# A change to a kernel

A Trainium2 kernel in Tile. Each change is traced through the code before it is run; then its result is given, and at the end why.

## The inputs

From the reference program:

~~~python
kernel_name = 'mk_conv_preact_d2_conv_nhwc64_970ad4'
~~~

The reference program's inputs, by name, type and shape:

~~~text
x: float32 [1, 512, 512, 64]
L0_conv_src_mask: int32 [1, 512]
L0_conv_norm_scale: float32 [64]
L0_conv_norm_bias: float32 [64]
L0_conv_Wl: float32 [64, 128]
L0_conv_bl: float32 [128]
L0_conv_Wr: float32 [64, 128]
L0_conv_br: float32 [128]
L0_conv_Wlg: float32 [64, 128]
L0_conv_blg: float32 [128]
L0_conv_Wrg: float32 [64, 128]
L0_conv_brg: float32 [128]
L0_conv_Wog: float32 [64, 128]
L0_conv_bog: float32 [128]
L0_conv_out_norm_scale: float32 [128]
L0_conv_out_norm_bias: float32 [128]
L0_conv_Wo: float32 [128, 64]
L0_conv_bo: float32 [64]
L1_conv_src_mask: int32 [1, 512]
L1_conv_norm_scale: float32 [64]
L1_conv_norm_bias: float32 [64]
L1_conv_Wl: float32 [64, 128]
L1_conv_bl: float32 [128]
L1_conv_Wr: float32 [64, 128]
L1_conv_br: float32 [128]
L1_conv_Wlg: float32 [64, 128]
L1_conv_blg: float32 [128]
L1_conv_Wrg: float32 [64, 128]
L1_conv_brg: float32 [128]
L1_conv_Wog: float32 [64, 128]
L1_conv_bog: float32 [128]
L1_conv_out_norm_scale: float32 [128]
L1_conv_out_norm_bias: float32 [128]
L1_conv_Wo: float32 [128, 64]
L1_conv_bo: float32 [64]
~~~

## The kernel

This version passes the check below.

~~~python
from contextlib import ExitStack
import concourse.bass as bass
import concourse.tile as tile
from concourse import mybir
from concourse._compat import with_exitstack
from concourse.masks import make_identity
F32 = mybir.dt.float32
I32 = mybir.dt.int32
AF = mybir.ActivationFunctionType
ALU = mybir.AluOpType
AX = mybir.AxisListType
PSUM = bass.MemoryType.PSUM
DRAM = bass.MemoryType.DRAM
P = 128
WIN = 4
NEAR = 2 * WIN + 1
S = 64
R4 = 4
JC = 128
JW = 24
JU = 8
NU = JC // JU
SUB = 4
LATE = 4
STEP = P - 2 * WIN
AW = S + 3 * WIN
HB = 8
HA = 8
NA = 4
NB = 32
GN_EPS = 1e-5
LN_EPS = 1e-6
_NAMES = [
    "src_mask", "norm_scale", "norm_bias", "Wl", "bl", "Wr", "br", "Wlg", "blg", "Wrg", "brg",
    "Wog", "bog", "out_norm_scale", "out_norm_bias", "Wo", "bo",
]
def col(v: bass.AP) -> bass.AP:
    return v.rearrange("(p o) -> p o", o=1)
def row(v: bass.AP) -> bass.AP:
    return v.rearrange("(o n) -> o n", o=1)
def mid(v: bass.AP, n: int) -> bass.AP:
    p, c = v.shape
    return v.unsqueeze(1).broadcast_to([p, n, c])
def last(v: bass.AP, n: int) -> bass.AP:
    p, c = v.shape
    return v.unsqueeze(2).broadcast_to([p, c, n])
class Chunk:
    def __init__(self, c: int, n: int):
        per = n // JC
        whole = (n // STEP) * per
        self.c, self.odd = c, c % 2
        self.b, cc = divmod(c, per) if c < whole else (n // STEP, 0)
        self.row = STEP * self.b
        self.tail = c == whole
        rows = n - self.row
        self.place = (JC - JW) * self.odd
        if self.tail:
            self.groups = [(self.row, JC * q) for q in range(P // rows)]
            spans = [(q * rows // R4, WIN // R4, rows // R4) for q in range(P // rows)]
        else:
            self.groups = [(self.row + 32 * r, JC * cc) for r in range(4)]
            spans = [(0, WIN // R4 if self.b else 0, (P - WIN) // R4)]
        self.rows = rows if self.tail else P
        self.wide = R4 * sum(hi - lo for _, lo, hi in spans)
        self.at = self.place + (JC - self.wide) * self.odd
        subs = [(k + self.odd) % SUB for k in range(SUB)]
        self.subs = subs
        self.steps = [(s, g) for s in subs for g in range(4)]
        if self.odd:
            self.steps[-4:] = [(0, g) for g in (3, 2, 0, 1)]
        self.units, col = [], self.at
        for q, (base, lo, hi) in enumerate(spans):
            i = lo
            while i < hi:
                ni = 1 if col % JU or i + 1 == hi else 2
                self.units.append((col, ni, base + i, R4 * i, q if self.tail else cc))
                col += ni * R4
                i += ni
        first = self.place + (JC - JW if not self.odd else 0)
        def turn(u):
            if self.tail:
                return 0
            if not self.odd:
                return 0 if u[1] == 1 else 1 if u[0] >= first else 2
            return 3 if JC <= u[0] < JC + JU else 0
        self.units.sort(key=lambda u: (turn(u), u[0]))
@with_exitstack
def tile_two_banded_layers(
    ctx: ExitStack,
    tc: tile.TileContext,
    x: bass.AP,
    layers: list,
    out: bass.AP,
):
    nc = tc.nc
    _, L, _, D = x.shape
    H = layers[0]["Wl"].shape[1]
    x, out = x[0], out[0]
    G = D // 2
    chunks = [Chunk(c, L) for c in range(L // STEP * (L // JC) + 1)]
    n_blocks = chunks[-1].b + 1
    const = ctx.enter_context(tc.tile_pool(name="const", bufs=1))
    sm = ctx.enter_context(tc.tile_pool(name="sm", bufs=2))
    dram = ctx.enter_context(tc.tile_pool(name="dram", bufs=1, space=DRAM))
    ps2 = ctx.enter_context(tc.tile_pool(name="ps2", bufs=2, space=PSUM))
    first = ctx.enter_context(ExitStack())
    ps = first.enter_context(tc.tile_pool(name="ps", bufs=3, space=PSUM))
    psa = first.enter_context(tc.tile_pool(name="psa", bufs=1, space=PSUM))
    mid_x = dram.tile([L, L, D], F32, name="mid_x")
    left_of = dram.tile([n_blocks, P, H * AW], F32, name="left_of")
    ident = const.tile([P, P], F32, name="ident")
    make_identity(nc, ident)
    same = const.tile([P, D], F32, name="same")
    nc.vector.tensor_tensor(same, ident[:, :D], ident[:, D:], ALU.add)
    pair = const.tile([P, G], F32, name="pair")
    nc.vector.tensor_reduce(pair, same.rearrange("p (g t) -> p g t", t=2), AX.X, ALU.add)
    nc.vector.tensor_scalar(
        same.rearrange("p (g t) -> p g t", t=2), last(pair, 2), 1.0 / (2.0 * L * L), None, ALU.mult
    )
    def one_bank():
        return ps.tile([P, 512], F32, tag="ps", name="bank")
    def two_banks():
        return ps2.tile([P, 1024], F32, tag="ps2", name="banks")
    def rsqrt(o: bass.AP, v: bass.AP, vec=nc.vector, e=nc.vector):
        p, n = v.shape
        t, u = (
            sm.tile([P, 3 * NB], F32, tag=f"rsqrt{i}", name="rsqrt", bufs=1)[:p, :n]
            for i in range(2)
        )
        vec.tensor_scalar(
            o.bitcast(I32), v.bitcast(I32), -0.5, float(0x5F3759DF), ALU.mult, ALU.add
        )
        e.tensor_tensor(t, o, o, ALU.mult)
        e.tensor_tensor(t, t, v, ALU.mult)
        e.tensor_scalar(u, t, -10.0 / 3.0, None, ALU.add)
        e.tensor_tensor(t, t, u, ALU.mult)
        e.tensor_scalar(t, t, 5.0, None, ALU.add)
        e.tensor_tensor(o, o, t, ALU.mult)
        e.tensor_tensor(t, o, o, ALU.mult)
        e.tensor_tensor(t, t, v, ALU.mult)
        e.tensor_scalar(t, t, -27.0 / 1024.0, 0.5625, ALU.mult, ALU.add)
        e.tensor_tensor(o, o, t, ALU.mult)
    PARTS = (
        ("right", 2 * H), ("left", 2 * H), ("gate", H), ("Wo", D), ("ob", 1), ("add", 2 * D),
        ("m", L // JC), ("m2", L // JC), ("near", NEAR * R4),
    )
    n_pack = sum(n for _, n in PARTS)
    def views(pack: bass.AP) -> dict:
        r, at = {}, 0
        for nm, n in PARTS:
            r[nm] = pack[:, at : at + n]
            at += n
        return r
    def runs(n0: int, n1: int):
        n = n0
        while n < n1:
            r, k = divmod(n, NEAR)
            m = min(NEAR - k, n1 - n)
            yield n - n0, r, k, m
            n += m
    def strided(v: bass.AP, at: int, *dims) -> bass.AP:
        return bass.AP(tensor=v.tensor, offset=v.offset + at, ap=[list(d) for d in dims])
    def fetch_layer(i: int, w: dict, tmp) -> dict:
        def new(nm: str, shape: list, dt=F32):
            f[nm] = tmp.tile(shape, dt, name=f"{nm}_{i}")
            return f[nm]
        f = {}
        load = nc.scalar.dma_start
        new("raw", [P, 5 * H])
        new("ns", [P, 1])
        new("nb", [P, 1])
        for e in range(2):
            part = slice(e * D, (e + 1) * D)
            for n, nm in enumerate(("r", "rg", "l", "lg", "og")):
                load(f["raw"][part, n * H : (n + 1) * H], w[f"W{nm}"])
            load(f["ns"][part], col(w["norm_scale"]))
            load(f["nb"][part], col(w["norm_bias"]))
        new("brow", [1, 5 * H])
        for n, nm in enumerate(("r", "rg", "l", "lg", "og")):
            load(f["brow"][:, n * H : (n + 1) * H], row(w[f"b{nm}"]))
        load(new("osc", [H, 1]), col(w["out_norm_scale"]))
        load(new("obr", [H, 1]), col(w["out_norm_bias"]))
        load(new("wo", [H, D]), w["Wo"])
        load(new("bo", [1, D]), row(w["bo"]))
        load(new("mi", [1, L], I32), w["src_mask"])
        load(new("mq", [P, R4], I32), w["src_mask"][0].rearrange("(q r) -> q r", r=R4))
        nc.gpsimd.memset(new("ci", [P, R4, NEAR], I32), 0)
        load(f["ci"][1 : P - 1], strided(w["src_mask"], R4 - WIN, (R4, P - 2), (1, R4), (1, NEAR)))
        m = w["src_mask"]
        for r in range(R4):
            load(f["ci"][:1, r, WIN - r :], m[:, : NEAR - WIN + r])
            load(f["ci"][P - 1 :, r, : NEAR - 1 - r], m[:, L - NEAR + 1 + r :])
        return f
    def solve_layer(i: int, f: dict, r: dict, tmp, half: bass.AP):
        raw, brow = f["raw"], f["brow"]
        nc.vector.tensor_scalar(brow, brow, 1.0 / D, None, ALU.mult)
        hb = tmp.tile([P, P], F32, tag="hb", name=f"hb{i}")
        nc.vector.tensor_scalar(hb, half, f["nb"], None, ALU.mult)
        aug = tmp.tile([P, 5 * H], F32, tag="aug", name=f"aug{i}")
        nc.vector.tensor_scalar(aug, raw, f["ns"], None, ALU.mult)
        for nm, lo, hi in (("right", 0, 2), ("left", 2, 4), ("gate", 4, 5)):
            lo, hi = lo * H, hi * H
            pm = one_bank()[:, : hi - lo]
            nc.tensor.matmul(pm, lhsT=half, rhs=aug[:, lo:hi], start=True, stop=True)
            pb = one_bank()[:, : hi - lo]
            nc.tensor.matmul(pb, lhsT=hb, rhs=raw[:, lo:hi], start=True, stop=False)
            nc.tensor.matmul(pb, lhsT=ones_row, rhs=brow[:, lo:hi], start=False, stop=True)
            nc.vector.tensor_tensor(r[nm], aug[:, lo:hi], pm, ALU.subtract)
            nc.vector.tensor_tensor(r[nm], r[nm], pb, ALU.add)
        osc = f["osc"]
        tiny = tmp.tile([H, 1], F32, tag="tiny", name=f"tiny{i}")
        nc.vector.tensor_tensor(tiny, osc, osc, ALU.mult)
        nc.vector.tensor_scalar(tiny, tiny, 1e-37, None, ALU.is_lt)
        keep_os = tmp.tile([H, 1], F32, tag="keep_os", name=f"keep_os{i}")
        nc.vector.tensor_scalar(keep_os, tiny, -1.0, 1.0, ALU.mult, ALU.add)
        nc.vector.tensor_tensor(osc, osc, keep_os, ALU.mult)
        nc.vector.tensor_scalar(tiny, tiny, 1e-18, None, ALU.mult)
        nc.vector.tensor_tensor(osc, osc, tiny, ALU.add)
        inv = tmp.tile([H, 1], F32, tag="inv", name=f"inv{i}")
        nc.vector.reciprocal(inv, osc)
        nc.vector.tensor_tensor(r["ob"], f["obr"], inv, ALU.mult)
        nc.vector.tensor_scalar(r["Wo"], f["wo"], osc, None, ALU.mult)
        pb = one_bank()
        nc.tensor.matmul(pb[:, :D], lhsT=ones_row, rhs=f["bo"], start=True, stop=True)
        add = r["add"].rearrange("p (t c) -> p t c", c=D)
        nc.vector.tensor_copy(add[:, 0, :], pb[:, :D])
        mf = tmp.tile([1, L], F32, tag="mf", name=f"mf{i}")
        nc.vector.tensor_copy(mf, f["mi"])
        pm = one_bank()
        mt = tmp.tile([1, L], F32, tag="mt", name=f"mt{i}")
        nc.vector.tensor_copy(
            mt.rearrange("o (n t k) -> o n t k", t=2, k=2),
            mf.rearrange("o (n k t) -> o n t k", t=2, k=2),
        )
        for q in range(L // JC):
            nc.tensor.matmul(
                pm[:, q : q + 1], lhsT=mt[:, q * JC : (q + 1) * JC], rhs=ones_row[:, :1],
                start=True, stop=True,
            )
        nc.vector.tensor_copy(r["m"], pm[:, : L // JC])
        nc.vector.tensor_tensor(r["m2"], r["m"], r["m"], ALU.mult)
        nc.vector.tensor_scalar(r["m2"], r["m2"], 1.0 / H, None, ALU.mult)
        nc.vector.tensor_copy(r["near"].rearrange("p (r k) -> p r k", k=NEAR), f["ci"])
        mq = tmp.tile([P, R4], F32, tag="mqf", name=f"mqf{i}")
        nc.vector.tensor_copy(mq, f["mq"])
        nc.vector.tensor_tensor(mq, mq, mq, ALU.mult)
        near = r["near"].rearrange("p (r k) -> p r k", k=NEAR)
        nc.vector.tensor_tensor(near, near, last(mq, NEAR), ALU.mult)
    def shifted(i: int, r: dict, tmp):
        add = r["add"].rearrange("p (t c) -> p t c", c=D)
        if i == 0:
            bias = tmp.tile([P, G], F32, name="bias")
            nc.vector.tensor_reduce(
                bias, add[:, 0, :].rearrange("p (g t) -> p g t", t=2), AX.X, ALU.add
            )
            nc.vector.scalar_tensor_tensor(bias, bias, 0.5, total, ALU.mult, ALU.add)
            spread(shift, bias)
        op = ALU.add if i else ALU.subtract
        nc.vector.tensor_tensor(add[:, 0, :], add[:, 0, :], shift, op)
        nc.vector.tensor_copy(add[:, 1, :], add[:, 0, :])
    def spread(o: bass.AP, v: bass.AP):
        nc.vector.tensor_copy(o.rearrange("p (g t) -> p g t", t=2), last(v, 2))
    ga = const.tile([P, D], F32, name="ga")
    gb = const.tile([P, D], F32, name="gb")
    def group_affine(mean: bass.AP, var: bass.AP, pool):
        ve = pool.tile([P, D], F32, name="g_ve")
        nc.vector.tensor_scalar(ve, var, GN_EPS, None, ALU.add)
        rsqrt(ga, ve)
        nc.vector.scalar_tensor_tensor(gb, mean, -1.0, ga, ALU.mult, ALU.mult)
    def input_stats(meanwhile):
        flat = x.rearrange("h w c -> (h w) c").rearrange("(p n) c -> p n c", p=P)
        per = L * L // P
        nt = min(128, per)
        n_t = per // nt
        with tc.tile_pool(name="gnx", bufs=3) as gx, tc.tile_pool(name="gns", bufs=1) as gs:
            st = gs.tile([P, G, n_t, 6], F32, name="gn_st")
            for t in range(n_t):
                xt = gx.tile([P, nt, D], F32, name="gn_x")
                en.sync.dma_start(xt, flat[:, t * nt : (t + 1) * nt, :])
                for g in range(G):
                    en.vector.bn_stats(st[:, g, t, :], xt[:, :, 2 * g : 2 * g + 2])
                meanwhile(t)
            parts = st.rearrange("p g t (s k) -> p g (t s) k", k=3)
            nm = 2 * n_t
            mean = gs.tile([P, G], F32, name="gn_mean")
            own = gs.tile([P, G], F32, name="gn_own")
            between = gs.tile([P, G], F32, name="gn_between")
            off = gs.tile([P, G, nm], F32, name="gn_off")
            nc.vector.tensor_reduce(mean, parts[:, :, :, 1], AX.X, ALU.add)
            nc.vector.tensor_scalar(mean, mean, 1.0 / nm, None, ALU.mult)
            nc.vector.tensor_tensor(off, parts[:, :, :, 1], last(mean, nm), ALU.subtract)
            nc.vector.tensor_reduce(own, parts[:, :, :, 2], AX.X, ALU.add)
            nc.vector.tensor_tensor(off, off, off, ALU.mult)
            nc.vector.tensor_reduce(between, off, AX.X, ALU.add)
            nc.vector.scalar_tensor_tensor(own, own, 1.0 / nt, between, ALU.mult, ALU.add)
            pm = one_bank()
            nc.tensor.matmul(pm[:, :G], lhsT=all_ones, rhs=mean, start=True, stop=True)
            tot = total
            nc.vector.tensor_scalar(tot, pm[:, :G], 1.0 / P, None, ALU.mult)
            dev = gs.tile([P, G], F32, name="gn_dev")
            nc.vector.tensor_tensor(dev, mean, tot, ALU.subtract)
            nc.vector.tensor_tensor(dev, dev, dev, ALU.mult)
            nc.vector.scalar_tensor_tensor(dev, own, 1.0 / nm, dev, ALU.mult, ALU.add)
            pv = one_bank()
            nc.tensor.matmul(pv[:, :G], lhsT=all_ones, rhs=dev, start=True, stop=True)
            var = gs.tile([P, G], F32, name="gn_var")
            nc.vector.tensor_scalar(var, pv[:, :G], 1.0 / P, None, ALU.mult)
            mc = gs.tile([P, D], F32, name="gn_mc")
            vc = gs.tile([P, D], F32, name="gn_vc")
            spread(mc, tot)
            spread(vc, var)
            group_affine(mc, vc, gs)
    pack = const.tile([P, n_pack], F32, name="pack")
    spare = dram.tile([P, n_pack], F32, name="spare")
    w = views(pack)
    class InOrder:
        def __init__(self, engine):
            self.engine = engine
        def __getattr__(self, name: str):
            f = getattr(self.engine, name)
            return lambda *a, **k: tc.keep_in_program_order(f(*a, **k))
    class en:
        tensor, vector, scalar, gpsimd, sync = map(
            InOrder, (nc.tensor, nc.vector, nc.scalar, nc.gpsimd, nc.sync)
        )
    zp = ctx.enter_context(tc.tile_pool(name="zp", bufs=12))
    class Unit:
        def __init__(self, at: int, group: tuple = None, s: int = 0, r: int = 0, near=None):
            self.at, self.group, self.s, self.r, self.near = at, group, s, r, near
    def load(src: bass.AP, u: Unit):
        u.z = zp.tile([P, JU, D], F32, tag="z", name="z")
        if u.near is None:
            i, j = u.group
            en.sync.dma_start(
                u.z.rearrange("p j c -> p (j c)"),
                strided(
                    src, (i * L + j + 32 * u.s) * D, (L * D, 32), (JU * D, 4), (1, JU * D)
                ),
            )
            return
        spans = [(0, u.near, u.near + JU)]
        if u.near + JU > NEAR * R4:
            spans = [(o, u.near, u.near + R4) for o in range(0, JU, R4)]
        for o0, n0, n1 in spans:
            for o, r, k, m in runs(n0, n1):
                z = u.z[:, o0 + o : o0 + o + m, :].rearrange("q m c -> q (m c)")
                at, q0, q1 = r * (L + 1) + k - WIN, 0, P
                pieces = []
                if r == 0 and k < WIN:
                    q0, g = 1, min(m, WIN - k)
                    pieces = [(0, 0, g, 0), (0, g, m, at + g)]
                if r == R4 - 1 and k + m > WIN + 1:
                    q1, g = P - 1, max(0, WIN + 1 - k)
                    end = (P - 1) * R4 * (L + 1) + at
                    pieces = [(P - 1, 0, g, end), (P - 1, g, m, L * L - m)]
                en.sync.dma_start(
                    z[q0:q1],
                    strided(
                        src, (q0 * R4 * (L + 1) + at) * D, (R4 * (L + 1) * D, q1 - q0), (1, m * D)
                    ),
                )
                for q, g0, g1, a in pieces:
                    if g0 < g1:
                        en.sync.dma_start(
                            z[q : q + 1, g0 * D : g1 * D],
                            strided(src, a * D, (D, 1), (1, (g1 - g0) * D)),
                        )
    def affine(u: Unit, engine):
        engine.tensor_tensor(u.z, u.z, mid(ga, JU), ALU.mult)
        engine.tensor_tensor(u.z, u.z, mid(gb, JU), ALU.add)
    def inner_stats(u: Unit, st: bass.AP, k: int):
        en.vector.bn_stats(st[:, k, :], u.z[:, 2 * k : 2 * k + 2, :].rearrange("p t c -> p c t"))
    def inner_norm(u: Unit):
        z = u.z.rearrange("p (k t) c -> p k t c", t=2)
        m = u.mean.unsqueeze(3).broadcast_to([P, JU // 2, 2, D])
        en.gpsimd.tensor_tensor(z, z, m, ALU.subtract)
        en.gpsimd.tensor_tensor(u.z, u.z, last(u.rs, D), ALU.mult)
    def transposed(u: Unit):
        if u.near is None and u.at > NU:
            u.pt = [two_banks().rearrange("c (n x) -> c n x", n=2)[:, :, : JU // 2 * S]]
            halves = [u.pt[0][:, n] for n in range(2)]
        else:
            halves = [one_bank()[:, : JU // 2 * S] for n in range(2)]
            u.pt = [h.unsqueeze(1) for h in halves]
        for k in range(JU // 2):
            for n in range(2):
                part = slice(n * S, (n + 1) * S)
                o = halves[n][:, k * S : (k + 1) * S]
                if u.near is None:
                    o = halves[n].rearrange("c (i k g) -> c k i g", i=16, k=4)[:, k]
                en.tensor.transpose(
                    o, u.z[part, 2 * k : 2 * k + 2, :].rearrange("p j c -> p (j c)"),
                    ident[part, part],
                )
    def kept(u: Unit):
        if u.near is None:
            if u.r == 0:
                zT[u.at // 4] = ztp.tile([P, 4, 512], F32, tag="zT", name="zT")
            u.t = zT[u.at // 4][:, u.r]
            to = u.t.rearrange("c (n x) -> c n x", n=2)
        else:
            u.t = ztg.tile([P, 512], F32, tag="zg", name="zn")
            to = u.t.rearrange("c (k n p) -> c n k p", n=2, p=S)
        for n, pt in enumerate(u.pt):
            v = pt if u.near is None else pt.rearrange("c n (k p) -> c n k p", p=S)
            en.scalar.activation(to[:, n : n + pt.shape[1]], v, AF.Identity, bias=1.0)
        if u.near is None:
            en.sync.dma_start(later[u.at // NU][:, u.s, u.r * 512 : (u.r + 1) * 512], u.t)
    def projected(of, q: int, w: bass.AP):
        pr = two_banks().rearrange("p (e k h) -> p e k h", e=2, k=2)
        for k in range(2):
            for e in range(2):
                part = slice(e * D, (e + 1) * D)
                en.tensor.matmul(
                    pr[:, e, k, :], lhsT=of(part, 2 * q + k), rhs=w[part], start=True, stop=True
                )
        return pr
    class Right:
        def __init__(self, n: int, g: int, at: int):
            self.n, self.g, self.at = n, g, at
    def right(u: Right, q: int, w: dict):
        t = zT[u.n].rearrange("c r (i k g) -> c k g (r i)", k=4, g=4)
        pr = projected(lambda part, k: t[part, k, u.g], q, w["right"])
        pr = pr.rearrange("p e k h -> p (e k) h")
        sg = wk.tile([P, 4, H], F32, tag="sg", name="sg", bufs=2)
        en.scalar.activation(sg, pr[:, :, H:], AF.Sigmoid)
        en.vector.tensor_tensor(
            RO[:, :, u.at + 4 * q : u.at + 4 * q + 4, :],
            pr[:, :, :H].rearrange("p j (h t) -> p h j t", t=2),
            sg.rearrange("p j (h t) -> p h j t", t=2), ALU.mult,
        )
    def left(u: Unit, q: int, w: dict):
        n0 = u.near + 4 * q
        pr = projected(
            lambda part, k: u.t[part].rearrange("c (k p) -> c k p", p=P)[:, k], q, w["left"]
        )
        sg = wk.tile([P, 4, H], F32, tag="sg", name="sg", bufs=2)
        en.scalar.activation(sg, pr.rearrange("p e k h -> p (e k) h")[:, :, H:], AF.Sigmoid)
        sg = sg.rearrange("p (e k) h -> p e k h", e=2)
        near = w["near"][:, n0 : n0 + 4].rearrange("p (k e) -> p e k", e=2).unsqueeze(3)
        en.gpsimd.tensor_tensor(sg, sg, near.broadcast_to([P, 2, 2, H]), ALU.mult)
        side = RO[:, :, JC + 32 : JC + 32 + NEAR * R4 // 2 * 2, :].rearrange("p h j t -> p h (j t)")
        side = side.rearrange("p h (t n) -> p h t n", t=2)
        for e in range(2):
            en.vector.tensor_tensor(
                side[:, :, :, n0 + e : n0 + 4 : 2].rearrange("p h t k -> p k h t"),
                pr[:, e, :, :H].rearrange("p k (h t) -> p k h t", t=2),
                sg[:, e].rearrange("p k (h t) -> p k h t", t=2), ALU.mult,
            )
        for r in range(R4):
            if not n0 < NEAR * (r + 1) <= n0 + 4:
                continue
            for q0, nq, row, a in spots:
                for t in range(2):
                    en.sync.dma_start(
                        strided(
                            left_of, ((row + r) * H + t) * AW + a + r,
                            (R4 * H * AW + R4, nq), (2 * AW, H // 2), (1, NEAR),
                        ),
                        side[q0 : q0 + nq, :, t, NEAR * r : NEAR * (r + 1)],
                    )
    spots = []
    for b in range(n_blocks - 1):
        for e in range(2):
            spots.append(((STEP * b + e * S) // R4, S // R4, b * P + e * S, WIN * e))
    tail = chunks[-1]
    for q in range(len(tail.groups)):
        spots.append((
            tail.row // R4, tail.rows // R4, tail.b * P + q * tail.rows,
            q * tail.rows % S // tail.rows * (tail.rows + WIN),
        ))
    def take_left(c: int, h: int) -> bass.AP:
        A = lp.tile([P, HA, AW], F32, tag="A", name="A")
        en.sync.dma_start(
            A.rearrange("p h a -> p (h a)"),
            left_of[chunks[c].b][:, h * HA * AW : (h + 1) * HA * AW],
        )
        return A
    def mix(c: Chunk, A: bass.AP, h0: int):
        W = c.wide
        m1 = W // 2 if c.tail else S
        m0 = W // 2 if c.tail else W - S + 2 * WIN
        v = m0 + m1 - W
        n = HB if HB * m0 <= 512 else HB // 2
        todo = []
        for h1 in range(h0, h0 + HB, n):
            pb = two_banks()
            ph = [
                pb[:, e * 512 : e * 512 + n * m].rearrange("j (h w) -> j h w", w=m)
                for e, m in enumerate((m0, m1))
            ]
            for h in range(n):
                for e in range(2):
                    part, o = slice(e * S, (e + 1) * S), ph[e][:, h]
                    a = A[part, h1 % HA + h]
                    if c.tail:
                        rhs = a[:, : 2 * (c.rows + WIN)].rearrange("p (q x) -> p q x", q=2)
                        rhs = rhs[:, :, 2 * WIN : c.rows + WIN]
                        o = o.rearrange("j (q x) -> j q x", q=2)
                    else:
                        rhs = a[:, WIN : WIN + m1] if e else a[:, S + 2 * WIN - m0 : S + 2 * WIN]
                    en.tensor.matmul(
                        o, lhsT=RO[part, (h1 + h) // 2, c.place : c.place + JC, h % 2], rhs=rhs,
                        start=True, stop=True,
                    )
            o = RO[:, h1 // 2 : (h1 + n) // 2, c.at : c.at + W, :]
            x, y = (p.rearrange("j (h t) w -> j h w t", t=2) for p in ph)
            en.scalar.copy(o[:, :, :m0], x)
            en.vector.tensor_copy(o[:, :, m0:], y[:, :, v:])
            if v:
                o = o[:, :, m0 - v : m0]
                todo.append((o, o, y[:, :, :v], ALU.add))
        for args in todo:
            en.vector.tensor_tensor(*args)
    class Out:
        def __init__(self, c: Chunk, unit: tuple):
            self.chunk = c
            self.c, self.ni, self.i4, i, self.m = unit
            row, self.j = c.groups[self.m] if c.tail else c.groups[0]
            self.row, self.n_looks = row + i, 2 * self.ni
            self.k = c.units.index(unit)
            self.last = self.k == len(c.units) - 1
    def out_stats(o: Out, st: bass.AP, k: int):
        en.vector.bn_stats(
            st[:, k, :],
            RO[:, :, o.c + 2 * k : o.c + 2 * k + 2, :].rearrange("p h j t -> p h t j"),
        )
    def solve(w: dict, ins: list, outs: list, sti, sto):
        ni, no = len(ins) * JU, R4 * sum(o.ni for o in outs)
        spans = []
        for o in outs:
            n = R4 * o.ni
            if spans and spans[-1][0] == o.m:
                n += spans.pop()[1]
            spans.append((o.m, n))
        v = sm.tile([P, 3 * NB], F32, tag="var", name="var", bufs=1)[:, : ni + no]
        r = sm.tile([P, 3 * NB], F32, tag="rs", name="rs", bufs=3)[:, : ni + no]
        if ni:
            en.vector.tensor_scalar(
                v[:, :ni].rearrange("p (k t) -> p k t", t=2), sti[:, : ni // 2, 2::3],
                1.0 / D, LN_EPS, ALU.mult, ALU.add,
            )
            for n, u in enumerate(ins):
                u.rs = r[:, n * JU : (n + 1) * JU]
        if no:
            at = 0
            for m, n in spans:
                en.vector.tensor_scalar(
                    v[:, ni + at : ni + at + n].rearrange("p (k t) -> p k t", t=2),
                    sto[:, at // 2 : (at + n) // 2, 2::3],
                    w["m2"][:, m : m + 1], LN_EPS, ALU.mult, ALU.add,
                )
                at += n
            nm = sm.tile([P, NB + R4], F32, tag="nm", name="nm")[:, :no]
            en.vector.tensor_scalar(
                nm.rearrange("p (k t) -> p k t", t=2), sto[:, : no // 2, 1::3], -1.0, None,
                ALU.mult,
            )
        rsqrt(r, v, en.vector, en.gpsimd)
        if no:
            ro = r[:, ni:]
            at = 0
            for m, n in spans:
                en.gpsimd.tensor_scalar(
                    ro[:, at : at + n], ro[:, at : at + n], w["m"][:, m : m + 1], None, ALU.mult
                )
                at += n
            en.gpsimd.tensor_tensor(nm, nm, ro, ALU.mult)
            at = 0
            for o in outs:
                n = R4 * o.ni
                o.rs, o.nm = ro[:, at : at + n], nm[:, at : at + n]
                at += n
    def norm(o: Out):
        o.on = onp.tile([P, JU, H], F32, tag="on", name="on")
        for j in range(R4 * o.ni):
            en.scalar.activation(
                o.on[:, j, :].rearrange("p (h t) -> p h t", t=2), RO[:, :, o.c + j, :],
                AF.Identity, bias=o.nm[:, j : j + 1], scale=o.rs[:, j : j + 1],
            )
    def recall(o: Out):
        t = ztg.tile([P, 512], F32, tag="zg", name="zg")
        o.t = t[:, : 256 * o.ni].rearrange("c (s x) -> c s x", s=SUB)
        en.sync.dma_start(o.t, later[o.chunk.c][:, :, o.i4 * S : (o.i4 + o.ni) * S])
    def gates(o: Out, w: dict):
        n = 256 * o.ni
        pgs = [one_bank()[:, :n] for e in range(2)]
        for k in range(4):
            for e, pg in enumerate(pgs):
                part = slice(e * D, (e + 1) * D)
                en.tensor.matmul(
                    pg.rearrange("h (k y s g) -> h k s y g", k=4, s=SUB, g=4)[:, k],
                    lhsT=w["gate"][part],
                    rhs=o.t[part].rearrange("c s (y k g) -> c k s y g", k=4, g=4)[:, k],
                    start=True, stop=True,
                )
        g = gp.tile([H, 1024], F32, tag="gate", name="gate")
        o.g = g[:, : 2 * n]
        to = o.g.rearrange("h (q e k x) -> h e q k x", q=2, e=2, k=2)
        for e, pg in enumerate(pgs):
            en.scalar.activation(
                to[:, e], pg.rearrange("h (q k x) -> h q k x", q=2, k=2), AF.Sigmoid
            )
    def turned(o: Out, w: dict, acc_to):
        ni = o.ni
        pts = [one_bank()[:, : 256 * ni] for n in range(2)]
        for i in range(R4 * ni):
            for n, pt in enumerate(pts):
                part = slice(n * S, (n + 1) * S)
                v = pt.rearrange("h (r y s) -> h y s r", r=JU, s=JU)
                en.tensor.transpose(v[:, i], o.on[part, i, :], ident[part, part])
        z = ZH[o.n % len(ZH)][:, : 512 * ni].rearrange("h (x n s) -> h n x s", n=2, s=JU)
        g = o.g.rearrange("h (x n s) -> h n x s", n=2, s=JU)
        for n, pt in enumerate(pts):
            more = {"accum_out": acc_to(n)} if acc_to else {}
            en.vector.scalar_tensor_tensor(
                z[:, n], pt.rearrange("h (x s) -> h x s", s=JU), w["ob"], g[:, n],
                ALU.add, ALU.mult, **more,
            )
    def rows_of(v: bass.AP, o: Out):
        return strided(
            v, (o.row * L + o.j) * D, (L * D, R4 * o.ni), (JU * D, JC // JU), (1, JU * D)
        )
    def fetch(src: bass.AP, o: Out, w: dict, n: int):
        o.n, o.xr = n, XR[n % len(XR)]
        en.sync.dma_start(o.xr[: o.ni * S], rows_of(src, o))
    def biased(o: Out, w: dict):
        f = o.xr[: o.ni * S].rearrange("p (j c) -> p j c", c=2 * D)
        en.gpsimd.tensor_tensor(f, f, mid(w["add"][: o.ni * S], JU // 2), ALU.add)
    def end(dst: bass.AP, o: Out, w: dict):
        ni = o.ni
        po = one_bank()
        z = ZH[o.n % len(ZH)][:, : 512 * ni].rearrange(
            "h (q t k i x) -> h q k t i x", q=2, t=2, k=2, i=ni
        )
        for r in range(JU):
            q, k, t = r // 4, r // 2 % 2, r % 2
            for i in range(ni):
                en.tensor.matmul(
                    po[i * S : (i + 1) * S, r * D : (r + 1) * D], lhsT=z[:, q, k, t, i],
                    rhs=w["Wo"], start=True, stop=True,
                )
        f = o.xr[: ni * S]
        en.vector.tensor_tensor(f, po[: ni * S], f, ALU.add)
        en.sync.dma_start(rows_of(dst, o), f)
    def sums(o: Out, first: bool, final: bool):
        n = o.ni * S
        for r in range(JU):
            v, t = o.xr[:n, r * D : (r + 1) * D], r % 2
            en.tensor.matmul(
                acc[t * D : (t + 1) * D], lhsT=v, rhs=v,
                start=first and r < 2, stop=final and r >= JU - 2,
            )
    def layer(src: bass.AP, dst: bass.AP, w: dict, stats: bool, then=None):
        n_chunks = len(chunks)
        units, rights, outs, lefts, mixes, looks, slabs = {}, {}, {}, {}, {}, {}, {}
        free = NA * [NU]
        slots = [(10, 6), (11, 6), (12, 6)], [(13, 3), (14, 3), (15, 3), (16, 7)]
        slots += tuple([(n + k, 4) for k in range(4)] for n in (17, 21))
        for ch in chunks:
            c = ch.c
            t0 = (c + 1) * NU + LATE
            for k in range(NU):
                r = k % 4
                units[c * NU + k] = Unit(c * NU + k, group=ch.groups[r], s=ch.subs[k // 4], r=r)
                s, g = ch.steps[k]
                rights[c * NU + LATE + k] = Right(
                    c * SUB + ch.subs.index(s), g, ch.place + s * 32 + g * JU
                )
            ahead_one = len(ch.units) == NU and not ch.tail
            k = t0 + 14 - ahead_one
            own = [Out(ch, u) for u in ch.units]
            for f, o in enumerate(own):
                outs[k + f] = o
            f = 0
            for n, spots_of in enumerate(slots):
                m = 4 + (ahead_one and n == 0)
                todo = [(o, k) for o in own[f : f + m] for k in range(o.n_looks)]
                f += m
                size = 5 if n == 0 and not ahead_one else None
                for at, cap in spots_of:
                    cap = cap if size is None or at == spots_of[-1][0] else size
                    looks.setdefault(t0 + at, []).extend(todo[:cap])
                    todo = todo[cap:]
                assert not todo
            step = [t0 + n for n, k in enumerate((2, 1, 2, 2, 1, 2, 1, 2, 2, 1)) for _ in range(k)]
            for n, t in enumerate(step):
                mixes.setdefault(t, []).append((c, n * HB))
            for h in range(H // HA):
                slabs.setdefault(free[-NA], []).append((c, h))
                free.append(step[(h + 1) * (HA // HB) - 1] + 1)
        for n in range(0, NEAR * R4, JU):
            t = 1 + n // JU * 2
            lefts[t] = Unit(t, near=n)
        first_t, last_t = min(outs), max(outs)
        def inputs(t: int) -> list:
            return [d[t] for d in (units, lefts) if t in d]
        loads, affines, inners = {}, {}, {}
        count = [1, 1, 2, 1, 2, 1, 1, 2, 1, 1, 1, 0, 1, 1, 0, 0]
        ahead = {}
        done = -4 - NU
        for t in range(-7 - NU, n_chunks * NU):
            for _ in range(1 if 0 <= t < NU else count[t % NU]):
                ahead[done + 7] = t
                done += 1
        for t in range(n_chunks * NU):
            for u in inputs(t):
                loads.setdefault(ahead[t] - 2, []).append(u)
                affines.setdefault(ahead[t], []).append(u)
                inners.setdefault(ahead[t] + 1, []).append((t, u))
        early = [u for t in sorted(loads) for u in loads[t] if u.near is None and u.at < 7]
        for u in early:
            load(src, u)
        yield
        A, sti, sto, then_affine, tot = {}, {}, None, [], None
        for t in range(min(loads), last_t + 3):
            if then and t == max(units) + 2:
                then()
            for u in loads.get(t, []):
                if u not in early:
                    load(src, u)
            if t + 1 in outs:
                fetch(src, outs[t + 1], w, t + 1)
            for c, h in slabs.get(t, []):
                A[c, h] = take_left(c, h)
            if t + 2 in outs:
                recall(outs[t + 2])
            looking = []
            for o, k in looks.get(t, []):
                if sto is None:
                    sto = sm.tile([P, NB // 2 + 2, 6], F32, tag="sto", name="sto"), []
                st, os = sto
                if k == 0:
                    os.append(o)
                n = sum(p.n_looks for p in os[:-1])
                looking.append((o, st[:, n : n + o.n_looks, :], k))
            for v in looking[:3]:
                out_stats(*v)
            for u in affines.pop(t, []):
                affine(u, en.vector if u.at < NU + 4 else en.gpsimd)
            if t % 4 == 0 and t > NU:
                then_affine = affines.pop(t + 1, [])
            todo = []
            for at, u in inners.get(t, []):
                key = (at + 1) // 4
                if key not in sti:
                    sti[key] = sm.tile([P, 3 * NB // 4, 6], F32, tag="sti", name="sti", bufs=3), []
                st, us = sti[key]
                n = len(us) * (JU // 2)
                u.mean = st[:, n : n + JU // 2, 1::3]
                todo += [(u, st[:, n : n + JU // 2, :], k) for k in range(JU // 2)]
                us.append(u)
            if t in rights:
                right(rights[t], 0, w)
            for v in looking[3:5]:
                out_stats(*v)
            if t in outs:
                gates(outs[t], w)
            if t in rights:
                right(rights[t], 1, w)
            if t in lefts:
                for q in range(min(JU, NEAR * R4 - lefts[t].near) // 4):
                    left(lefts[t], q, w)
            for u in inputs(t + 2):
                inner_norm(u)
            if t in outs:
                o = outs[t]
                if stats and (tot is None or o.chunk is not tot[0]):
                    tot = o.chunk, sm.tile([H, 2 * NU], F32, tag="tot", name="tot")
                    en.vector.memset(tot[1], 0.0)
                i = 2 * o.k
                turned(o, w, (lambda n: tot[1][:, i + n : i + n + 1]) if stats else None)
                if stats and o.last:
                    en.vector.tensor_reduce(
                        whole[:, o.chunk.c : o.chunk.c + 1], tot[1], AX.X, ALU.add
                    )
            for u in inputs(t + 1):
                transposed(u)
                kept(u)
            if t in outs:
                biased(outs[t], w)
            for v in looking[5:]:
                out_stats(*v)
            for v in todo:
                inner_stats(*v)
            if t - 1 in outs:
                end(dst, outs[t - 1], w)
            if stats and t - 2 in outs:
                sums(outs[t - 2], t - 2 == first_t, t - 2 == last_t)
            if t % 4 == 0:
                st, us = sti.pop((t + 4) // 4, (None, []))
                so, os = sto or (None, [])
                sto = None
                for u in then_affine:
                    affine(u, en.gpsimd)
                then_affine = []
                if us or os:
                    solve(w, us, os, st, so)
            if t + 1 in outs:
                norm(outs[t + 1])
            for n, (c, h0) in enumerate(mixes.get(t, [])):
                mix(chunks[c], A[c, h0 // HA], h0)
    class Slices:
        def __init__(self, t: bass.AP):
            self.t, self.at = t.rearrange("p j h -> p (j h)"), 0
        def tile(self, shape: list, dtype, name: str, tag: str = None) -> bass.AP:
            n = shape[1] * (shape[2] if len(shape) > 2 else 1)
            v = self.t[:, self.at : self.at + n]
            self.at += n
            return v.rearrange("p (i c) -> p i c", i=shape[1]) if len(shape) > 2 else v
    def mid_stats(sm):
        sums = sm.tile([P, 2], F32, tag="t_sums", name="t_sums")
        sq = sm.tile([P, D], F32, tag="t_sq", name="t_sq")
        every = sm.tile([H, 1], F32, tag="t_all", name="t_all")
        nc.vector.tensor_reduce(every, whole, AX.X, ALU.add)
        ps_sum = one_bank()
        nc.tensor.matmul(ps_sum[:D, :1], lhsT=w["Wo"], rhs=every, start=True, stop=True)
        nc.vector.memset(sums, 0.0)
        nc.vector.tensor_copy(sums[:D, 0:1], ps_sum[:D, :1])
        for t in range(2):
            part = slice(t * D, (t + 1) * D)
            nc.vector.tensor_tensor(sq[part], acc[part], ident[part, part], ALU.mult)
        nc.vector.tensor_reduce(sums[:, 1:2], sq, AX.X, ALU.add)
        rhs = sm.tile([P, 2, D], F32, tag="t_rhs", name="t_rhs")
        for i in range(2):
            nc.vector.tensor_scalar(rhs[:, i, :], same, sums[:, i : i + 1], None, ALU.mult)
        ones = sm.tile([P, P], F32, tag="t_ones", name="t_ones")
        nc.vector.memset(ones, 1.0)
        pm = one_bank()[:, : 2 * D]
        nc.tensor.matmul(
            pm, lhsT=ones, rhs=rhs.rearrange("p i c -> p (i c)"), start=True, stop=True
        )
        ev = sm.tile([P, 2 * D], F32, tag="t_ev", name="t_ev")
        nc.vector.tensor_copy(ev, pm)
        var = sm.tile([P, D], F32, tag="t_var", name="t_var")
        nc.vector.tensor_tensor(var, ev[:, :D], ev[:, :D], ALU.mult)
        nc.vector.tensor_tensor(var, ev[:, D:], var, ALU.subtract)
        nc.vector.tensor_scalar(var, var, 0.0, None, ALU.max)
        group_affine(ev[:, :D], var, sm)
    two = layer(mid_x, out, w, False)
    one = layer(x, mid_x, w, True, lambda: next(two))
    with tc.tile_pool(name="setup", bufs=1) as tmp:
        all_ones = tmp.tile([P, P], F32, name="all_ones")
        nc.vector.memset(all_ones, 1.0)
        ones_row = tmp.tile([1, P], F32, name="ones_row")
        nc.vector.memset(ones_row, 1.0)
        shift = tmp.tile([P, D], F32, name="shift")
        total = tmp.tile([P, G], F32, name="total")
        half = tmp.tile([P, P], F32, name="half")
        nc.vector.memset(half, 0.0)
        for e in range(2):
            nc.vector.memset(half[e * D : (e + 1) * D, e * D : (e + 1) * D], 1.0 / D)
        nothing = tmp.tile([P, H * AW // 2], F32, name="nothing")
        nc.gpsimd.memset(nothing, 0.0)
        got = [fetch_layer(i, v, tmp) for i, v in enumerate(layers)]
        later_pack = tmp.tile([P, n_pack], F32, name="later_pack")
        def meanwhile(t: int):
            if t in (7, 11):
                i = int(t == 11)
                solve_layer(i, got[i], (w, views(later_pack))[i], tmp, half)
        input_stats(meanwhile)
        next(one)
        for b in range(n_blocks):
            for i in range(2):
                en.sync.dma_start(
                    left_of[b][:, i * H * AW // 2 : (i + 1) * H * AW // 2], nothing
                )
        for i, r in enumerate((w, views(later_pack))):
            shifted(i, r, tmp)
        nc.scalar.dma_start(spare, later_pack)
    keep = ctx.enter_context(tc.tile_pool(name="keep", bufs=1))
    RO = keep.tile([P, H // 2, 2 * JC - JW, 2], F32, name="RO")
    XR = [keep.tile([P, JU * D], F32, name=f"XR{i}") for i in range(4)]
    ZH = [keep.tile([H, 1024], F32, name=f"ZH{i}") for i in range(2)]
    whole = keep.tile([H, len(chunks)], F32, name="whole")
    acc = psa.tile([P, 512], F32, name="acc")[:, :D]
    zT = {}
    later = dram.tile([len(chunks), P, SUB, 2048], F32, name="later")
    ztp = ctx.enter_context(tc.tile_pool(name="ztp", bufs=2))
    ztg = ctx.enter_context(tc.tile_pool(name="ztg", bufs=2))
    lp = ctx.enter_context(tc.tile_pool(name="lp", bufs=NA))
    wk = ctx.enter_context(tc.tile_pool(name="wk", bufs=3))
    onp = ctx.enter_context(tc.tile_pool(name="onp", bufs=1))
    gp = ctx.enter_context(tc.tile_pool(name="gp", bufs=1))
    next(one, None)
    nc.sync.dma_start(pack, spare)
    mid_stats(Slices(onp.tile([P, JU, H], F32, tag="on", name="on")))
    first.close()
    ps = ctx.enter_context(tc.tile_pool(name="ps_all", bufs=4, space=PSUM))
    next(two, None)
_INS = ["x"] + [f"L{i}_conv_{n}" for i in range(2) for n in _NAMES]
def build(arrays):
    import concourse.bacc as _bacc
    nc = _bacc.Bacc("TRN2", target_bir_lowering=False, num_devices=1)
    aps = {}
    for name in _INS:
        a = arrays[f"in_{name}_dram"]
        aps[name] = nc.dram_tensor(
            f"in_{name}_dram", a.shape, mybir.dt.from_np(a.dtype), kind="ExternalInput"
        ).ap()
    out = nc.dram_tensor("out_0_dram", aps["x"].shape, F32, kind="ExternalOutput").ap()
    layers = [{n: aps[f"L{i}_conv_{n}"] for n in _NAMES} for i in range(2)]
    with tile.TileContext(nc) as tc:
        tile_two_banded_layers(tc, aps["x"], layers, out)
    return nc
def kernel(**inputs):
    import numpy as _np
    from concourse.bass_utils import run_bass_kernel_spmd as _run
    arrays = {f"in_{n}_dram": _np.ascontiguousarray(inputs[n]) for n in _INS}
    nc = build(arrays)
    r = _run(nc, [arrays], core_ids=[0])
    return r.results[0]["out_0_dram"]
~~~

## The check

Each version is built for the chip and then run in the instruction-level simulator with its race detector on. The run must end, and the outputs must be finite and agree with the reference within bounds. A version can fail by a data race, a semaphore race, a deadlock, NaN or inf, wrong values, a read of memory that it has not written, or a refusal by the build. The simulator fills memory that was never written with NaN and refuses most reads of bytes that still belong to an earlier tile. Tile gives a tile its slot at its first write; tiles of one tag take their slots in the order in which the code first writes them, while other ready work may be reordered; a deadlock over slots is found when the kernel is built. The race detector takes semaphore waits and drains, with what follows from them, as order. Queue order serves between TensorE's matmuls and transposes, except in the row-tile case below; on another engine it does not order a compute instruction's write after an earlier compute instruction's read, whatever the distance. It also counts as data races, when nothing orders them, two engines on one PSUM bank and 32-partition quadrant, reads included; two matmuls from different row tiles of one tiling mode into one bank and quadrant; and two Pool instructions in which different Q7 cores both read or both write the same 16 partitions, the cores being counted from each operand's start partition. A wait on an engine's compute instruction covers its earlier compute instructions. Most reads of SBUF or PSUM bytes last written under another tensor's name are refused, padding included.

## Change 1, to the kernel above

~~~diff
--- before.py
+++ after.py
@@ -510,8 +510,9 @@
             if v:
                 o = o[:, :, m0 - v : m0]
                 todo.append((o, o, y[:, :, :v], ALU.add))
-        for args in todo:
-            en.vector.tensor_tensor(*args)
+            if n < HB:
+                en.vector.tensor_tensor(*todo.pop())
+        return todo
     class Out:
         def __init__(self, c: Chunk, unit: tuple):
             self.chunk = c
@@ -798,8 +799,11 @@
                     solve(w, us, os, st, so)
             if t + 1 in outs:
                 norm(outs[t + 1])
-            for n, (c, h0) in enumerate(mixes.get(t, [])):
-                mix(chunks[c], A[c, h0 // HA], h0)
+            both = []
+            for c, h0 in mixes.get(t, []):
+                both += mix(chunks[c], A[c, h0 // HA], h0)
+            for args in both:
+                en.vector.tensor_tensor(*args)
     class Slices:
         def __init__(self, t: bass.AP):
             self.t, self.at = t.rearrange("p j h -> p (j h)"), 0
~~~

### Trace

1. Hunks, in order.
 - In `mix`, the closing `for args in todo` loop goes. Inside the `h1` loop, `if n < HB:` emits `todo.pop()` at once, and `return todo` is added. Touched: the seam add, which reads bank 1 of a `ps2` tile and reads and writes `RO`.
 - In `layer`, `both` collects what each `mix` of a step returns, and the adds follow after all mixes of that step. Touched: the lifetime of `ps2` tiles (bufs=2, two banks each) and the order of VectorE work.

2. Sizes. `P*R4` gives L = 512, so `per` = 4, `whole` = 16, and the tail has row 480 with 32 rows. The `step` counts sum to 2+1+2+2+1+2+1+2+2+1 = 16 mixes of `HB` = 8, which fits H = 128. At most two mixes fall on one t.
 - Block 0 (c = 0..3): the span is (0, 0, 31), wide 124, m0 = 124-64+8 = 68, m1 = 64, v = 8. 8*68 = 544 > 512, so n = 4.
 - Blocks 1..3: the span is (0, 1, 31), wide 120, m0 = 64, v = 8, and 512 <= 512 gives n = 8.
 - Tail (c = 16): four spans of 7, wide 112, m0 = m1 = 56, v = 0, n = 8.

3. Can `todo.pop()` meet an empty list? It runs only for n = 4, which is block 0 alone. There v = 8, so `todo.append(...)` has just run in the same trip. The tail has v = 0 but n = 8, so it skips the pop and returns []. For block 0 both halves pop their own entry and the list returned is empty. No add is lost or doubled: n = 8 with v = 8 returns exactly one entry, which the caller emits.

4. Does a `ps2` slot run out? Middle chunk, c = 5, two mixes at one t: mix 1 takes pb1, mix 2 takes pb2, and neither is released before its deferred add. Two slots serve two tiles, and no third `two_banks()` comes between. The next user is a later step's `right`, `left` or `transposed`, written after `for args in both`. Its first write waits for the adds, which already stand earlier in VectorE's stream.
 Is there a cycle through mix 2? Its matmuls need only the slot of an older `projected` or `transposed` tile. Those readers were all written earlier in the step or before it. VectorE's copy of pb2 waits on TensorE, which waits on nothing deferred. Chain: matmul 2, copy 2, add 1, add 2; no loop arises.

5. Block 0 with two mixes writes four tiles: pb1, pb2, pb3, pb4. Were adds deferred here, pb3 would need pb1's slot while add 1 stood behind it in program order. The early pop prevents that: add 1 is emitted in trip one, add 2 in trip two, so pb3 waits on an add already queued. In the last trip the same holds for pb4 after add 2. The `if n < HB` line closes this.

6. Do the deferred adds hit stale or changed `RO` bytes? Add 1 targets rows `h1//2 .. (h1+8)//2`, columns `c.at+m0-8 .. c.at+m0`. Mix 2 reads and writes rows of the next `h0`, four pair-rows further on, so the regions are disjoint. Within one mix the ScalarE copy writes `o[:, :, :m0]`, which holds the seam, before the add in program order; Tile tracks that as a dependency. The VectorE copy takes `o[:, :, m0:]`, apart from the seam.
 Can a consumer come first? `out_stats` and `norm` of this chunk's columns stand at t0+10 or later, while mixes end at t0+9. At t0+9 the adds close the iteration, so readers in the next see them earlier in the program.

7. PSUM banks. x lies in bank 0 of each tile and y in bank 1 (`e * 512`, 512 fp32 being one 2 KiB bank). The deferred add reads pb1 bank 1 while ScalarE may read pb2 bank 0: different banks. TensorE can write pb1 again only after release, which covers the add. The Trainium skill's PSUM page makes two engines on one bank and quadrant a collision; no new pair of that sort appears. The add keeps one PSUM input and one SBUF input, legal as that page states.

8. Python names: `both` and `args` clash with nothing read later, and the dropped loop variable `n` in `layer` is not used after the loop. Block 0's `args` tuples keep the per-trip `o` and `y`, since tuples hold the values. The `A` tiles are read only by matmuls, whose order is unchanged.

9. Weighing: the riskiest access is the deferred read of pb1 across mix 2. It closes because n = 8 uses one tile per mix with at most two mixes per step, and n = 4 drains in its own trip. No fault has been found; the forecast is that it passes.

Verdict before the run: it passes the check (chance of passing: 95 in 100).

### Result

The version passed the check.

## Why change 1 passed

A near version deadlocked:

~~~text
DeadlockException: Deadlock detected!
Tile banks_2258 (needed by I-2259, InstMatmult from kernel.py::321) is waiting for a slot of tag 'ps2' of pool 'ps2' (bufs=2); all of that tag's slots are held by banks_2236, banks_2247.
Tile A_2290 (needed by I-2291, InstDMACopy from kernel.py::321) is waiting for a slot of tag 'A' (without tag= or offset=, a tile's tag is its name) of pool 'lp' (bufs=4); all of that tag's slots are held by A_2000, A_2002, A_2004, A_2288.
If the tiles on a line above must be live at the same time, raise bufs= for their tag or give some of them another tag.
  line 912, in kernel: nc = build(arrays)
  line 905, in build: with tile.TileContext(nc) as tc:
~~~

From that version to this one:

~~~diff
--- before.py
+++ after.py
@@ -511,4 +511,6 @@
                 o = o[:, :, m0 - v : m0]
                 todo.append((o, o, y[:, :, :v], ALU.add))
+            if n < HB:
+                en.vector.tensor_tensor(*todo.pop())
         return todo
     class Out:
~~~

The risk is that `mix` now returns its seam adds, so a `ps2` tile stays live until its add, while the tag has bufs=2. Deferral is safe only if at most two tiles are written before the adds come.

Blocks 1 to 3 have m0 = 64, and 8*64 = 512, so n = 8: one tile per mix. `step` puts at most two mixes on one t, so two tiles fill two slots and `for args in both` frees them before any later `two_banks()`. The tail has v = 0 and defers nothing.

Block 0 has m0 = 68. Since 8*68 = 544 exceeds 512, n = 4 and each mix takes two tiles. There `if n < HB:` with `en.vector.tensor_tensor(*todo.pop())` emits each add in its own trip.

The near version lacks those two lines. Its message shows banks_2258 waiting while banks_2236 and banks_2247 hold both slots. Ids 11 apart fit one n = 4 trip without an add: the tile, eight matmuls, two copies. The third tile is first written before the adds that would release the first two. The wait of A_2290 is likely a consequence.

The deciding rule is the message's: a tile waits for a slot of its tag. Before the change, each mix emitted its own adds at its end. The near version gave no program, so nothing reaches a chip.

The trace in hindsight. Step 5 decided it: it placed the danger at pb3 needing pb1's slot in block 0 and closed it with `if n < HB`. The near version's message shows that very shortage. Step 2's widths, m0 values, n values and the sum of 16 mixes recount correctly, as do step 3's one append per n = 4 trip and step 4's two tiles for two slots. H = 128 is not written as a number in the kernel, but `r["Wo"]` on P partitions, made from an [H, D] tile, gives it. The pass settles, for the build and the simulator, the doubts on slots, seam order and PSUM banks.

To carry over. When a change defers the last reader of a PSUM tile past a loop, count for every shape of the loop how many tiles of that tag are written before the deferred reads, and compare with bufs. Include the shape whose size test splits the work into more tiles.
